# A change to a kernel

A Trainium2 kernel in Tile for eight cores. Each change is traced through the code before it is run; then its result is given, and at the end why.

## The inputs

From the reference program:

~~~python
kernel_name = 'mk_flamingo_gated_d1_seqx_r4_69a3da'
~~~

The reference program's inputs, by name, type and shape, before any split over the cores:

~~~text
x: bfloat16 [8, 256, 1024]
ctx_4096: bfloat16 [8, 256, 1024]
g_xattn: bfloat16 [1]
g_ffn: bfloat16 [1]
L0_xattn_Wt: bfloat16 [256, 256]
L0_xattn_Wp: bfloat16 [256, 256]
L0_xattn_Wg: bfloat16 [256, 256]
L0_xattn_Wz: bfloat16 [256, 32]
L0_xattn_gn_w: bfloat16 [256]
L0_xattn_gn_b: bfloat16 [256]
L0_ffn_A_w: bfloat16 [512, 1024]
L0_ffn_B_w: bfloat16 [1024, 512]
L0_ffn_Wq_w: bfloat16 [16, 1024]
L0_ffn_keys: bfloat16 [64, 16]
~~~

## The kernel

This version passes the check below. Parts that the changes do not touch are left out, as marked.

~~~python
import concourse.bass as bass
from concourse import mybir
from concourse.libnrt import PhysicalAddress, get_dma_mask_from_physical, logical_to_physical_core_id
FP32 = mybir.dt.float32
BF16 = mybir.dt.bfloat16
ACT = mybir.ActivationFunctionType
ALU = mybir.AluOpType
ET = mybir.EngineType
# ... lines 9 to 34 stand in the diff
        "x": (AX, None, None),
        "ctx_4096": (AX, None, None),
        "L0_ffn_A_w": (AX, None),
        "L0_ffn_B_w": (AX, None),
    }
def kernel(tc, ins, outs):
    nc = tc.nc
    out = outs[0]
    x_d = ins["x"][0]
    c_d = ins["ctx_4096"][0]
    v, s, g, te = nc.vector, nc.scalar, nc.gpsimd, nc.tensor
    HS = [slice(0, H), slice(H, D)]
    with tc.sbuf_pool(name="cst", bufs=1) as cp, tc.psum_pool(name="pa", bufs=7) as pa, tc.psum_pool(
        name="pw", bufs=1
    ) as pw:
        def ps(name, dt=FP32):
            return pa.tile([P, 512 if dt == FP32 else 1024], dt, name=name, tag="a")
        def sb(name, shape, dt=FP32):
            return cp.tile(shape, dt, name=name)
        def flat(t):
            return t.rearrange("p a b -> p (a b)")
        x_s = sb("x_s", [P, 2, D], BF16)
        c_s = sb("c_s", [P, 2, D], BF16)
        wt_n = sb("wt_n", [P, 2, C], BF16)
        wz_n = sb("wz_n", [P, 2, 32], BF16)
        wp_n = sb("wp_n", [P, 2, C], BF16)
        wg_n = sb("wg_n", [P, 2, C], BF16)
        a_n = sb("a_n", [80, D], BF16)
        amn = sb("amn", [80, 1])
        amb = sb("amb", [80, P], BF16)
        b_n = sb("b_n", [P, N], BF16)
# ... lines 66 to 73 stand in the diff
        wu = sb("wu", [P, H], BF16)
        ident = sb("ident", [P, P], BF16)
        identf = sb("identf", [P, P])
        grp = sb("grp", [P, P])
        dum = sb("dum", [P, 2])
# ... lines 79 to 94 stand in the diff
            g.memset(identf[:], 0.0)
            g.affine_select(out=identf[:], in_=identf[:], compare_op=ALU.not_equal, fill=1.0, base=0,
                            pattern=[[-1, P]], channel_multiplier=1)
            g.tensor_copy(out=ident[:], in_=identf[:])
            with nc.allow_non_contiguous_dma(reason="tiny"):
                g.dma_start(out=gts[:, 0:1], in_=ins["g_xattn"][:].partition_broadcast(P))
# ... lines 101 to 106 stand in the diff
            v.memset(keys_n[:, 0:64], 0.0)
            v.memset(grp[:], 0.0)
            for i in range(4):
                v.memset(grp[32 * i : 32 * i + 32, 32 * i : 32 * i + 32], 1.0 / 32.0)
            v.memset(cT[:, :, C : C + 1], 0.25)
            tiles = {}
            ops = {}
            def op(f):
                ops[f.__name__] = f
                return f
            def ev(name, dst, src):
                (s.copy if name in ON_ACT else v.tensor_copy)(out=dst, in_=src)
            def rpow(dst, src):
                g.tensor_tensor(out=dst, in0=src, in1=mhalf[:, 0 : dst.shape[1]], op=ALU.pow)
            def new(name, dt=FP32):
                tiles[name] = ps(name, dt)
                return tiles[name]
            def transp(name, n, src, rows=P, width=P):
                pt = new(name, BF16)
                for j in range(n):
                    te.transpose(pt[:, j * width : j * width + width], src(j), ident[0:width, 0:width])
                return pt
            def oct(pt):
                return pt[:].rearrange("p (a b) -> p a b", a=8)
            warm_t = pw.tile([P, H], FP32, name="warm_t", tag="w")
            def fill(n):
                for i in range(n):
                    te.matmul(warm_t[:], lhsT=wu[:, 0:P], rhs=wu[:], start=True, stop=True)
            def small(name, shape, dt=FP32):
                if name not in tiles:
                    tiles[name] = sb(name, shape, dt)
                return tiles[name]
            x1 = sb("x1", [P, 2, D], BF16)
# ... lines 140 to 155 stand in the diff
            def wzt():
                transp("wzt", 2, lambda j: wzb[:, j, :])
            @op
            def wzte():
                s.activation(out=flat(wzT[:]), in_=tiles["wzt"][:, 0:256], func=ACT.Copy, scale=32.0)
            @op
            def wc():
                pt = new("wc")
                for ct in range(2):
                    for ot in range(2):
                        te.matmul(pt[:, ct * C + ot * P : ct * C + ot * P + P],
                                  lhsT=wt_n[:, ot, ct * P : ct * P + P], rhs=wzT[:, ot, :], start=True, stop=True)
            @op
            def wce():
                ev("wce", flat(wcT_[:]), tiles["wc"][:])
            @op
            def wpp():
                transp("wpp", 4, lambda j: wp_n[:, j % 2, (j // 2) * P : (j // 2) * P + P])
            @op
            def wpTe():
                ev("wpTe", flat(wpT_[:]), tiles["wpp"][:, 0:512])
            @op
            def asum():
                if "asum" in ON_ACT:
                    s.activation(out=flat(x1[:])[0:80, 0:D], in_=a_n[:], func=ACT.Copy, scale=1.0 / D, accum_out=amn[:])
                else:
                    v.tensor_scalar(out=flat(x1[:])[0:80, 0:D], in0=a_n[:], scalar1=1.0 / D, scalar2=0.0, op0=ALU.mult,
                                    op1=ALU.add, accum_out=amn[:])
            @op
            def ac():
                v.tensor_scalar(out=amb[:], in0=wu[0:80, 0:P], scalar1=amn[:], scalar2=None, op0=ALU.subtract)
            @op
            def aS():
                pt = new("aS")
                for j in range(8):
                    te.matmul(pt[:, j * 64 : j * 64 + 64], lhsT=a_n[0:64, j * P : j * P + P], rhs=ident[0:64, 0:64],
                              start=True, stop=False)
                    te.matmul(pt[:, j * 64 : j * 64 + 64], lhsT=amb[0:64, :], rhs=ident[0:64, 0:64], start=False,
# ... lines 194 to 200 stand in the diff
                te.transpose(pt[0:80, 0:E], keys_n[:], ident[0:E, 0:E])
            @op
# ... lines 203 to 247 stand in the diff
                cc.wait_inc(cc.sems[-2], 16, acquire=[a_r[:]])
            @op
            def bS():
                transp("bS", 4, lambda j: b_n[:, j * P : j * P + P])
            @op
            def bSe():
                ev("bSe", flat(b_m[:]), tiles["bS"][:, 0:512])
            @op
            def bc3():
                cc.remote_dma_broadcast_einops(b_r[:].rearrange("p r a b -> p r (a b)"), flat(b_m[:]),
                                               remote_sem=cc.sems[-1], repeat="R p f -> S p R f")
                cc.wait_inc(cc.sems[-1], 16, acquire=[b_r[:]])
            def wcT(ct, t):
                return wcT_[:, ct, t * P : t * P + P]
            def wpT(ct, t):
                return wpT_[:, ct, t * P : t * P + P]
            wgT = sb("wgT", [P, 2, C], BF16)
            @op
            def wgp():
                transp("wgp", 4, lambda j: wg_n[:, j % 2, (j // 2) * P : (j // 2) * P + P])
            @op
            def wgTe():
                ev("wgTe", flat(wgT[:]), tiles["wgp"][:, 0:512])
            tg = sb("tg", [P, 2])
# ... lines 272 to 275 left out
            rx = sb("rx", [P, 2])
# ... lines 277 to 281 left out
            def tgop():
                s.activation(out=tg[:], in_=gts[:], func=ACT.Tanh)
            @op
            def S():
                pt = new("S")
                for t in range(2):
                    for dt in range(8):
                        te.matmul(pt[:, t : t + 1], lhsT=cT[:, dt, t * P : t * P + P], rhs=cT[:, dt, C : C + 1],
                                  start=(dt == 0), stop=(dt == 7))
            @op
            def Sse():
                v.tensor_scalar(out=cmn[:], in0=tiles["S"][:, 0:2], scalar1=4.0 / D, scalar2=None, op0=ALU.mult)
                v.tensor_copy(out=Ss[:], in_=tiles["S"][:, 0:2])
            @op
            def SSg():
                g.tensor_copy(out=SS[:, :, 0], in_=Ss[:])
                g.tensor_tensor(out=SS[:, :, 1], in0=Ss[:], in1=SS[:, :, 0], op=ALU.subtract)
            @op
# ... lines 300 to 313 stand in the diff
            @op
            def summ():
                pt = new("G")
                for k in range(2):
                    for t in range(2):
                        for ct in range(2):
                            te.matmul(pt[:, 4 * k + 2 * t : 4 * k + 2 * t + 2],
                                      lhsT=wcT(ct, t) if k else wgT[:, ct, t * P : t * P + P],
                                      rhs=SS[:, ct, :], start=(ct == 0), stop=(ct == 1))
            @op
            def suma():
                v.tensor_copy(out=flat(Gs[:]), in_=tiles["G"][:, 0:8])
            @op
            def sumb():
                v.tensor_tensor(out=G1[:], in0=Gs[:, :, 0], in1=Gs[:, :, 1], op=ALU.add)
            @op
            def sumc():
                v.tensor_scalar(out=ust[:, :, 0], in0=G1[:, 2:4], scalar1=4.0 / D, scalar2=None, op0=ALU.mult)
            at = sb("at", [P, 2])
            na = sb("na", [P, 2])
            junk = sb("junk", [P, C], BF16)
            gwh = sb("gwh", [P, 2])
            rc0 = sb("rc0", [P, 2])
            dmu = sb("dmu", [P, 2])
            sc = sb("sc", [P, 2])
            ck = sb("ck", [P, 2])
            @op
            def gates():
# ... lines 342 to 344 left out
            def gates2():
                v.tensor_scalar(out=rc0[:], in0=gnwb[:, 1, :], scalar1=tg[:, 0:1], scalar2=None, op0=ALU.mult)
                v.tensor_scalar(out=tf[:], in0=tg[:, 1:2], scalar1=2.0, scalar2=None, op0=ALU.mult)
            sq = sb("sq", [P, D], BF16)
            var = sb("var", [P, 2, 2])
            vsum = sb("vsum", [P, 2])
            r2 = sb("r2", [P, 2])
            def per_tile(t):
                tsl = slice(t * P, t * P + P)
                T = str(t)
                x1T = sb("x1T" + T, [P, 8, P], BF16)
                zg = sb("zg" + T, [P, N], BF16)
                zT = sb("zT" + T, [P, 4, P], BF16)
                y = sb("y" + T, [P, D], BF16)
                tiles["y" + T] = y
# ... lines 360 to 366 stand in the diff
                rs = sb("rs" + T, [P, 1])
                m8 = sb("m8" + T, [P, 16])
# ... lines 369 to 374 stand in the diff
                def o(name):
                    def deco(fn):
                        ops[name] = fn
                        return fn
                    return deco
                @o("xTp" + T)
                def _():
                    transp("xTp" + T, 8, lambda j: x_s[:, t, j * P : j * P + P])
                @o("cTp" + T)
                def _():
                    transp("cTp" + T, 8, lambda j: c_s[:, t, j * P : j * P + P])
                def half_ops(h):
                    k = T + str(h)
                    d4 = slice(4 * h, 4 * h + 4)
                    def quad(pt):
                        return pt[:, HS[h]].rearrange("p (a b) -> p a b", a=4)
                    @o("xT" + k + "e")
                    def _():
                        ev("xT" + k + "e", xT[:, d4, tsl], quad(tiles["xTp" + T]))
                    @o("cT" + k + "e")
                    def _():
                        ev("cT" + k + "e", cT[:, d4, tsl], quad(tiles["cTp" + T]))
                    @o("M" + k)
                    def _():
                        pt = new("M" + T) if h == 0 else tiles["M" + T]
                        for dt in range(4 * h, 4 * h + 4):
                            te.matmul(pt[:, 0 : C + 1], lhsT=xT[:, dt, tsl], rhs=cT[:, dt, :], start=(dt == 0),
                                      stop=(dt == 7))
# ... lines 403 to 405 left out
                def _():
                    for h in range(2):
                        v.bn_stats(out=xbn[:, t, 6 * h : 6 * h + 6], in_=x_s[:, t, HS[h]])
                @o("ag" + T)
                def _():
                    v.bn_aggr(out=xmv[:, t, :], in_=xbn[:, t, :])
                    v.tensor_scalar(out=xve[:, t : t + 1], in0=xmv[:, t, 1:2], scalar1=1e-5, scalar2=None,
                                    op0=ALU.add)
                @o("rx" + T)
                def _():
                    rpow(rx[:, t : t + 1], xve[:, t : t + 1])
                def h_ops(h):
                    @o("hc" + T + str(h))
                    def _():
                        hch, ch, xh = hc[:, t, HS[h]], c_s[:, t, HS[h]], x_s[:, t, HS[h]]
                        if "hc" + T + str(h) in ON_POOL:
                            g.tensor_tensor(out=hch, in0=ch, in1=tg[:, 0:1].to_broadcast([P, H]), op=ALU.mult)
                            g.tensor_tensor(out=hch, in0=hch, in1=xh, op=ALU.add)
                        else:
                            v.scalar_tensor_tensor(out=hch, in0=ch, scalar=tg[:, 0:1], in1=xh, op0=ALU.mult,
                                                   op1=ALU.add)
                h_ops(0)
                h_ops(1)
                @o("mh" + T)
                def _():
                    src = tiles["M" + T][:, 0 : C + 1]
                    if "mh" + T in ON_ACT:
                        s.activation(out=mh[:, t, :], in_=src, func=ACT.Identity, scale=rx[:, t : t + 1])
                    else:
                        v.tensor_scalar(out=mh[:, t, :], in0=src, scalar1=rx[:, t : t + 1], scalar2=None,
                                        op0=ALU.mult)
                def u_ops(h):
                    k = T + str(h)
                    @o("u" + k)
                    def _():
                        pt = new("u" + k)
                        for ct in range(2):
                            te.matmul(pt[:], lhsT=wcT(ct, t), rhs=c_s[:, ct, HS[h]], start=(ct == 0), stop=(ct == 1))
                    @o("usq" + k)
# ... lines 445 to 502 stand in the diff
                                           op0=ALU.mult, op1=ALU.mult, accum_out=at[:, t : t + 1])
                @o("na" + T)
                def _():
                    v.scalar_tensor_tensor(out=na[:, t : t + 1], in0=tiles["T1" + T][:, C : C + 1],
                                           scalar=G1[:, t : t + 1], in1=at[:, t : t + 1], op0=ALU.mult,
                                           op1=ALU.subtract)
                @o("gu" + T)
                def _():
                    pt = new("gp" + T)
                    te.matmul(pt[:, 0:3], lhsT=grp[:], rhs=ust[:, t, :], start=True, stop=True)
                @o("gva" + T)
                def _():
                    v.tensor_scalar(out=gjk[:], in0=tiles["gp" + T][:, 1:3], scalar1=1.0, scalar2=0.0, op0=ALU.mult,
                                    op1=ALU.add, accum_out=gus[:, 1:2])
                @o("gvb" + T)
                def _():
                    v.tensor_copy(out=gus[:, 0:1], in_=tiles["gp" + T][:, 0:1])
                @o("gvc" + T)
                def _():
                    v.scalar_tensor_tensor(out=gvr[:], in0=gus[:, 0:1], scalar=gus[:, 0:1], in1=gus[:, 1:2],
                                           op0=ALU.mult, op1=ALU.subtract)
                @o("gvd" + T)
                def _():
# ... lines 526 to 534 stand in the diff
                @o("sab" + T)
                def _():
                    v.tensor_tensor(out=aw[:], in0=ga_(), in1=gwh[:, t : t + 1], op=ALU.mult)
                @o("sac" + T)
                def _():
                    v.tensor_scalar(out=av[:], in0=av[:], scalar1=ga_(), scalar2=1e-5, op0=ALU.mult, op1=ALU.add)
                @o("rs" + T)
                def _():
                    rpow(rs[:], av[:])
                @o("sb" + T)
                def _():
                    v.tensor_tensor(out=sc[:, t : t + 1], in0=aw[:], in1=rs[:], op=ALU.mult)
                @o("rwa" + T)
                def _():
                    v.tensor_scalar(out=dmu[:, t : t + 1], in0=gus[:, 0:1], scalar1=sc[:, t : t + 1], scalar2=-1.0,
                                    op0=ALU.mult, op1=ALU.mult)
# ... lines 551 to 609 stand in the diff
                @o("vs" + T)
                def _():
                    v.scalar_tensor_tensor(out=vst, in0=var[:, t, 0:1], scalar=1e-5, in1=var[:, t, 1:2], op0=ALU.add,
                                           op1=ALU.add)
                @o("r2" + T)
                def _():
# ... lines 616 to 625 stand in the diff
                    v.max(out=m8[:, 8:16], in_=s1[:])
# ... lines 627 to 642 stand in the diff
                @o("f" + T)
                def _():
                    v.tensor_tensor(out=f[:], in0=f[:], in1=rt[:], op=ALU.mult)
                def g_ops(h):
                    k = T + str(h)
                    zsl, esl = slice(h * C, h * C + C), slice(h * 32, h * 32 + 32)
                    @o("zg" + k)
                    def _():
# ... lines 651 to 665 stand in the diff
                            pt = tiles["o" + k] if k == "00" or j else new("o" + k)
                            for nt in range(2 * j, 2 * j + 2):
                                te.matmul(pt[:], lhsT=zT[:, nt, :], rhs=b_r[:, 4 * h : 4 * h + 4, nt, :],
                                          start=(k != "00" and nt == 0), stop=(nt == 3))
                    o_part(0)
                    o_part(1)
                    if k == "00":
                        @o("res" + k)
                        def _():
                            te.matmul(new("o" + k)[:], lhsT=ident[:], rhs=x1[:, t, HS[h]], start=True, stop=False)
                    else:
                        @o("y" + k)
                        def _():
                            v.scalar_tensor_tensor(out=y[:, HS[h]], in0=tiles["o" + k][:], scalar=ck[:, t : t + 1],
                                                   in1=x1[:, t, HS[h]], op0=ALU.add, op1=ALU.add)
                    def y_part(j):
                        name = "y" + k + str(j)
                        cols = slice(h * H + j * C, h * H + j * C + C)
                        src = slice(j * C, j * C + C)
                        @o(name)
                        def _():
                            if name in ON_ACT:
                                s.activation(out=y[:, cols], in_=tiles["o" + k][:, src], func=ACT.Identity,
                                             bias=ck[:, t : t + 1])
                            else:
                                v.tensor_scalar(out=y[:, cols], in0=tiles["o" + k][:, src],
                                                scalar1=ck[:, t : t + 1], scalar2=None, op0=ALU.add)
                    if k == "00":
                        y_part(0)
                        y_part(1)
                g_ops(0)
                g_ops(1)
            per_tile(0)
# ... lines 699 to 706 stand in the diff
                    root = PhysicalAddress.from_phys(
# ... lines 708 to 728 stand in the diff
~~~

## The check

Each version is built for the chip and then run in the instruction-level simulator with its race detector on. The run must end, and the outputs must be finite and agree with the reference within bounds. A version can fail by a data race, a semaphore race, a deadlock, NaN or inf, wrong values, a read of memory that it has not written, or a refusal by the build. The simulator fills memory that was never written with NaN and refuses most reads of bytes that still belong to an earlier tile. Tile gives a tile its slot at its first write; tiles of one tag take their slots in the order in which the code first writes them, while other ready work may be reordered; a deadlock over slots is found when the kernel is built.

## Change 1, to the kernel above

~~~diff
--- before.py
+++ after.py
@@ -9,26 +9,24 @@
 P = 128
 C, D, N, E, R = 256, 1024, 512, 64, 8
 H = 512
-CHUNKS = [(0, 0, 512), (0, 512, 1024), (1, 0, 512), (1, 512, 1024)]
 AX = ("core_a", "core_b", "hbm")
 ORDER = """
-fill.5 bn0 xTp0 xTp1 xT01e bn1 xT00e cTp0 xT10e ag0 cTp1 cT00e wzbg xT11e cT10e fill.1 wpp ag1 rx0 cT01e M10
-cT11e tgop rx1 wpTe kt wzt S kte hc01 wzte wgp asum M00 Sse gates wc wgTe SSg M11 gates2 wce hc10 hc00 M01 mh1
-u01 hh0 mh0 ac summ u00 uh01 usq01 T10 uh00 hmg usq00 suma sumb RR sumc at0 gu0 RRe na0 aS gvb0 gva0 gvc0 ga0
-aSe gvd0 crx coh0 coa0 saa0 cod0 sab0 sac0 coc0 bc2 coe0 cob0 rs0 cof0 u10 cRe xRe hc11 sb0 She u11 usq10 x101
-T11 vsa0 x103 usq11 vsb0 x100 x102 Su gu1 at1 Sue xq00 vsc0 bS gvb1 na1 xq00e r20 gva1 xq03 spx0 ga1 gvc1 bSe
-mx0 gvd1 xq01 mr0 xq02 saa1 z00 xq01e my0 bc3 sac1 xq02e ms0 sab1 rs1 rt0 z01 xq03e mk0 sm0 z02 ex0 sb1 x110
-res00 rc0 bma1 z030 f0 x111 xq10 z031 zg00 xq10e xq11 zg01 xq11e zq00 z10 rwa0 bmb1 zq00e x112 var10 zq01 x113
-o000 zq01e spx1 var11 xq12 mx1 o001 mr1 rwb0 xq12e o010 vs1 y001 y000 r21 xq13 my1 o011 ms1 xq13e g0 mk1 rwa1
-z11 sm1 y01 ex1 z12 rc1 rt1 g1 z130 f1 rwb1 z131 zg10 zg11 fill.1 zq10 zq10e zq11 zq11e o100 o101 o110 y10
-o111 g2 y11 g3
+fill.5 bn0 xTp0 xTp1 xT00e bn1 cTp0 xT10e xT01e cTp1 wzbg cT00e cT10e wzt wpp tgop cT11e xT11e M00 ag0 wzte
+cT01e M10 ag1 asum wc hc01 S rx1 M11 gates rx0 Sse wce hc11 M01 SSg mh1 wgp hmg wpTe mh0 u01 hc00 wgTe ml0 u00
+usq01 ml1 summ T1h0 ac usq00 suma kt T1l0 sumb sumc aS kte at0 gu0 na0 qk aSe T1h1 gva0 gvb0 qke ga0 gvc0 bS
+bc2 gvd0 T1l1 saa0 bSe u11 sac0 sab0 at1 rs0 u10 gates2 usq11 hc10 sb0 na1 x100 usq10 ga1 x101 fill.1 gu1 xq00
+gvb1 gva1 xq00e0 bma0 xq01 gvc1 xq00e1 bc3 bmb0 sab1 res00 gvd1 var01 xq01e1 xq01e0 saa1 sp00 sac1 sp01 var00
+rwa0 z001 rs1 mx0 rwb0 mr0 z000 sm0 my0 vs0 sb1 ms0 z010 r20 x110 x111 ex0 xq10 z011 ge0 xq10e1 rt0 xq10e0 rc0
+xq11 bma1 f0 zg00 z101 xq11e0 xq11e1 bmb1 zg01 zq00 var10 sp10 sp11 zq00e zq01 o000 var11 zq01e rwa1 mx1 o001
+mr1 sm1 vs1 rwb1 o010 r21 y000 y001 o011 my1 g0 rt1 ex1 ms1 z100 ge1 y01 z110 rc1 z111 g1 f1 zg10 zg11 fill.1
+zq10 zq10e zq11 zq11e o100 o101 o110 y10 o111 g2 y11 g3
 """.split()
 ON_ACT = set("""
-RRe Sue aSe asum bSe cRe cT00e cT01e mh1 wce wpTe xT00e xT01e xT10e xT11e xq00e xq01e xq02e xq03e xq10e xq11e
-xq12e xq13e y000 zq00e zq11e
+aSe asum bSe cT00e kte mh1 wce wgTe wpTe xT00e xT01e xT10e xT11e xq00e0 xq00e1 xq10e0 xq10e1 xq11e0 xq11e1
+y001 zq11e
 """.split())
 ON_POOL = set("""
-hc10 hc11
+hc00 hc10
 """.split())
 def input_shard_spec():
     return {
@@ -66,8 +64,9 @@
         gnwb = sb("gnwb", [P, 2, 2], BF16)
         gts = sb("gts", [P, 2], BF16)
         keys_n = sb("keys_n", [E, 80], BF16)
-        a_m = sb("a_m", [P, 512], BF16)
-        a_r = sb("a_r", [P, 8, 512], BF16)
+        a_m = sb("a_m", [P, 576], BF16)
+        a_r = sb("a_r", [P, 8, 576], BF16)
+        wq_n = sb("wq_n", [80, P], BF16)
         b_m = sb("b_m", [P, 4, P], BF16)
         b_r = sb("b_r", [P, 8, 4, P], BF16)
         recv = sb("recv", [P, 8, 2, D], BF16)
@@ -79,16 +78,21 @@
         mhalf = sb("mhalf", [P, 2])
         xT = sb("xT", [P, 8, C], BF16)
         cT = sb("cT", [P, 8, C + 1], BF16)
-        with tc.collective(replica_groups=[list(range(8))], shared_outs=[a_r[:], b_r[:], recv[:]], sems=4 * len(CHUNKS) + 2) as cc, tc.manual_schedule():
+        with tc.collective(replica_groups=[list(range(8))], shared_outs=[a_r[:], b_r[:], recv[:]], sems=18) as cc, tc.manual_schedule():
             dma = nc.sync.dma_start
+            def load(dst, nm):
+                dma(out=dst[:], in_=ins["L0_xattn_" + nm][:].rearrange("(t p) c -> p t c", p=P))
             for t in range(2):
                 dma(out=x_s[:, t, :], in_=x_d[t * P : (t + 1) * P, :])
             for t in range(2):
                 dma(out=c_s[:, t, :], in_=c_d[t * P : (t + 1) * P, :])
-            for dst, nm in ((wz_n, "Wz"), (wt_n, "Wt"), (wp_n, "Wp"), (wg_n, "Wg")):
-                dma(out=dst[:], in_=ins["L0_xattn_" + nm][:].rearrange("(t p) c -> p t c", p=P))
+            load(wz_n, "Wz")
+            load(wt_n, "Wt")
+            load(wp_n, "Wp")
+            load(wg_n, "Wg")
             dma(out=a_n[0:64, :], in_=ins["L0_ffn_A_w"][:])
             dma(out=b_n[:], in_=ins["L0_ffn_B_w"][:])
+            pid = g.partition_id()
             v.memset(wu[:], 0.0)
             v.memset(dum[:], 0.0)
             s.activation(out=dum[:], in_=dum[:], func=ACT.Exp)
@@ -101,6 +105,7 @@
                 g.dma_start(out=gts[:, 1:2], in_=ins["g_ffn"][:].partition_broadcast(P))
                 g.dma_start(out=keys_n[:, 64:80], in_=ins["L0_ffn_keys"][:])
                 g.dma_start(out=a_n[64:80, :], in_=ins["L0_ffn_Wq_w"][:])
+                g.dma_start(out=wq_n[64:80, :], in_=ins["L0_ffn_Wq_w"][:, bass.ds(pid * P, P)])
                 g.dma_start(out=gnwb[:, 0, :], in_=ins["L0_xattn_gn_w"][:].rearrange("(t p) -> p t", p=P))
                 g.dma_start(out=gnwb[:, 1, :], in_=ins["L0_xattn_gn_b"][:].rearrange("(t p) -> p t", p=P))
             v.memset(mhalf[:], -0.5)
@@ -140,16 +145,12 @@
             wzb = sb("wzb", [P, 2, P], BF16)
             wzT = sb("wzT", [P, 2, P], BF16)
             wcT_ = sb("wcT_", [P, 2, C], BF16)
-            wpT_ = sb("wpT_", [P, 2, C])
+            wpT_ = sb("wpT_", [P, 2, C], BF16)
             keysT = sb("keysT", [80, E], BF16)
-            wR = sb("wR", [P, 8, E], BF16)
-            cRs = sb("cRs", [P, 2, E], BF16)
-            Sh = sb("Sh", [P, 2, E])
-            Sus = sb("Sus", [P, 2, E])
             @op
             def wzbg():
                 for ot in range(2):
-                    g.tensor_tensor(out=wzb[:, ot, :].rearrange("p (a b) -> p a b", a=4),
+                    v.tensor_tensor(out=wzb[:, ot, :].rearrange("p (a b) -> p a b", a=4),
                                     in0=grp[:].rearrange("p (a b) -> p a b", a=4),
                                     in1=wz_n[:, ot, :].unsqueeze(1).to_broadcast([P, 4, 32]), op=ALU.mult)
             @op
@@ -194,7 +195,7 @@
                               stop=True)
             @op
             def aSe():
-                ev("aSe", a_m[:], tiles["aS"][:, 0:512])
+                ev("aSe", a_m[:, 0:512], tiles["aS"][:, 0:512])
             @op
             def kt():
                 pt = new("kt", BF16)
@@ -203,45 +204,13 @@
             def kte():
                 ev("kte", keysT[64:80, :], tiles["kt"][64:80, 0:E])
             @op
-            def RR():
-                pt = new("RR")
-                for dt in range(8):
-                    te.matmul(pt[:, dt * E : dt * E + E], lhsT=a_n[64:80, dt * P : dt * P + P], rhs=keysT[64:80, :],
-                              start=True, stop=False)
-                    te.matmul(pt[:, dt * E : dt * E + E], lhsT=amb[64:80, :], rhs=keysT[64:80, :], start=False,
-                              stop=True)
-            @op
-            def RRe():
-                ev("RRe", flat(wR[:]), tiles["RR"][:])
-            @op
-            def crx():
-                pt = new("cx")
-                for k, src in enumerate((cT, xT)):
-                    for t in range(2):
-                        o_ = (2 * k + t) * E
-                        for dt in range(8):
-                            te.matmul(pt[:, o_ : o_ + E], lhsT=src[:, dt, t * P : t * P + P], rhs=wR[:, dt, :],
-                                      start=(dt == 0), stop=(dt == 7))
-            @op
-            def cRe():
-                ev("cRe", flat(cRs[:]), tiles["cx"][:, 0 : 2 * E])
-            @op
-            def xRe():
-                v.tensor_copy(out=flat(Sh[:]), in_=tiles["cx"][:, 2 * E : 4 * E])
-            @op
-            def She():
-                v.scalar_tensor_tensor(out=flat(Sh[:]), in0=tiles["cx"][:, 0 : 2 * E], scalar=tg[:, 0:1],
-                                       in1=flat(Sh[:]), op0=ALU.mult, op1=ALU.add)
-            @op
-            def Su():
-                pt = new("Su")
-                for t in range(2):
-                    for ct in range(2):
-                        te.matmul(pt[:, t * E : t * E + E], lhsT=wcT(ct, t), rhs=cRs[:, ct, :], start=(ct == 0),
-                                  stop=(ct == 1))
-            @op
-            def Sue():
-                ev("Sue", flat(Sus[:]), tiles["Su"][:, 0 : 2 * E])
+            def qk():
+                pt = new("qk")
+                te.matmul(pt[:, 0:E], lhsT=wq_n[64:80, :], rhs=keysT[64:80, :], start=True, stop=False)
+                te.matmul(pt[:, 0:E], lhsT=amb[64:80, :], rhs=keysT[64:80, :], start=False, stop=True)
+            @op
+            def qke():
+                ev("qke", a_m[:, 512:576], tiles["qk"][:, 0:E])
             @op
             def bc2():
                 cc.remote_dma_broadcast_einops(a_r[:], a_m[:], remote_sem=cc.sems[-2], repeat="R p f -> S p R f")
@@ -300,14 +269,11 @@
             def hmg():
                 g.tensor_scalar(out=hm[:], in0=cmn[:], scalar1=tg[:, 0:1], scalar2=None, op0=ALU.mult)
                 g.tensor_tensor(out=hm[:], in0=hm[:], in1=xmv[:, :, 0], op=ALU.add)
-            mh = sb("mh", [P, 2, C + 1])
+            mh = sb("mh", [P, 2, C + 1], BF16)
+            ml = sb("ml", [P, 2, C + 1], BF16)
             hc = sb("hc", [P, 2, D], BF16)
             ujk = sb("ujk", [P, H], BF16)
-            ujk2 = sb("ujk2", [P, H], BF16)
             ust = sb("ust", [P, 2, 3])
-            uh = sb("uh", [P, 2])
-            hh = sb("hh", [P, 1])
-            co = sb("co", [P, 4])
             nb = sb("nb", [P, 2])
             Gs = sb("Gs", [P, 4, 2])
             G1 = sb("G1", [P, 4])
@@ -360,7 +326,6 @@
                 gus = sb("gus" + T, [P, 2])
                 gvr = sb("gvr" + T, [P, 1])
                 gjk = sb("gjk" + T, [P, 2])
-                sp = sb("sp" + T, [P, E])
                 rt = sb("rt" + T, [P, 1])
                 av = sb("av" + T, [P, 1])
                 aw = sb("aw" + T, [P, 1])
@@ -369,6 +334,7 @@
                 s1 = sb("s1" + T, [P, E])
                 s2 = sb("s2" + T, [P, E])
                 ex = sb("ex" + T, [P, E])
+                sm = sb("sm" + T, [P, E])
                 ge = sb("ge" + T, [P, E])
                 ss = sb("ss" + T, [P, 1])
                 f = sb("f" + T, [P, 1])
@@ -445,58 +411,56 @@
                     def _():
                         s.activation(out=ujk[:], in_=tiles["u" + k][:], func=ACT.Square, scale=1.0 / 32.0,
                                      accum_out=ust[:, t, 1 + h : 2 + h])
-                    @o("uh" + k)
-                    def _():
-                        v.scalar_tensor_tensor(out=ujk2[:], in0=tiles["u" + k][:], scalar=2.0 / D,
-                                               in1=hc[:, t, HS[h]], op0=ALU.mult, op1=ALU.mult,
-                                               accum_out=uh[:, h : h + 1])
-                def q_ops(q):
-                    k = T + str(q)
-                    h = q // 2
-                    cols = slice(q * C, q * C + C)
-                    d2 = (2 * q, 2 * q + 1)
                     @o("x1" + k)
                     def _():
-                        v.scalar_tensor_tensor(out=x1[:, t, cols],
-                                               in0=tiles["u" + T + str(h)][:, (q % 2) * C : (q % 2) * C + C],
-                                               scalar=sc[:, t : t + 1], in1=hc[:, t, cols], op0=ALU.mult,
-                                               op1=ALU.add)
+                        v.scalar_tensor_tensor(out=x1[:, t, HS[h]], in0=tiles["u" + k][:], scalar=sc[:, t : t + 1],
+                                               in1=hc[:, t, HS[h]], op0=ALU.mult, op1=ALU.add)
                     @o("xq" + k)
                     def _():
-                        pt = new("xq" + T, BF16) if q == 0 else tiles["xq" + T]
-                        for j in d2:
-                            te.transpose(pt[:, j * P : j * P + P], x1[:, t, j * P : j * P + P], ident[:])
+                        transp("xq" + k, 4, lambda j: x1[:, t, (4 * h + j) * P : (4 * h + j) * P + P])
+                    def x1T_evac(i):
+                        q = 2 * h + i
+                        @o("xq" + k + "e" + str(i))
+                        def _():
+                            ev("xq" + k + "e" + str(i), flat(x1T[:, 2 * q : 2 * q + 2, :]),
+                               tiles["xq" + k][:, i * C : i * C + C])
+                    x1T_evac(0)
+                    x1T_evac(1)
                     @o("xq" + k + "e")
                     def _():
-                        ev("xq" + k + "e", flat(x1T[:, 2 * q : 2 * q + 2, :]), tiles["xq" + T][:, cols])
-                    def z_part(name, halves):
-                        @o(name)
+                        ev("xq" + k + "e", flat(x1T[:, 4 * h : 4 * h + 4, :]), tiles["xq" + k][:, 0:H])
+                    @o("sp" + k)
+                    def _():
+                        pt = new("sp" + T) if h == 0 else tiles["sp" + T]
+                        for dt in range(4 * h, 4 * h + 4):
+                            te.matmul(pt[:, 0:E], lhsT=x1T[:, dt, :], rhs=a_r[:, dt, 512:576], start=(dt == 0),
+                                      stop=(dt == 7))
+                    def z_part(c):
+                        @o("z" + k + str(c))
                         def _():
-                            for c in halves:
-                                zk = "z" + T + "ab"[c]
-                                pt = new(zk) if q == 0 else tiles[zk]
-                                for dt in d2:
-                                    te.matmul(pt[:, 0:C], lhsT=x1T[:, dt, :],
-                                              rhs=a_r[:, 4 * c : 4 * c + 4, dt * 64 : dt * 64 + 64],
-                                              start=(dt == 0), stop=(dt == 7))
-                    if q < 3:
-                        z_part("z" + k, (0, 1))
-                    else:
-                        z_part("z" + k + "0", (0,))
-                        z_part("z" + k + "1", (1,))
-                for q in range(4):
-                    q_ops(q)
-                @o("spx" + T)
-                def _():
-                    v.scalar_tensor_tensor(out=sp[:], in0=Sus[:, t, :], scalar=sc[:, t : t + 1], in1=Sh[:, t, :],
-                                           op0=ALU.mult, op1=ALU.add)
+                            zk = "z" + T + "ab"[c]
+                            pt = new(zk) if h == 0 else tiles[zk]
+                            for dt in range(4 * h, 4 * h + 4):
+                                te.matmul(pt[:, 0:C], lhsT=x1T[:, dt, :],
+                                          rhs=a_r[:, 4 * c : 4 * c + 4, dt * 64 : dt * 64 + 64],
+                                          start=(dt == 0), stop=(dt == 7))
+                    z_part(0)
+                    z_part(1)
                 u_ops(0)
                 u_ops(1)
-                @o("T1" + T)
-                def _():
-                    pt = new("T1" + T)
-                    for ct in range(2):
-                        te.matmul(pt[:, 0 : C + 1], lhsT=wpT(ct, t), rhs=mh[:, ct, :], start=(ct == 0), stop=(ct == 1))
+                @o("ml" + T)
+                def _():
+                    v.scalar_tensor_tensor(out=ml[:, t, :], in0=tiles["M" + T][:, 0 : C + 1],
+                                           scalar=rx[:, t : t + 1], in1=mh[:, t, :], op0=ALU.mult, op1=ALU.subtract)
+                def t1_ops(k, w):
+                    @o("T1" + k + T)
+                    def _():
+                        pt = new("T1" + T) if k == "h" else tiles["T1" + T]
+                        for ct in range(2):
+                            te.matmul(pt[:, 0 : C + 1], lhsT=wpT(ct, t), rhs=w[:, ct, :],
+                                      start=(k == "h" and ct == 0), stop=(k == "l" and ct == 1))
+                t1_ops("h", mh)
+                t1_ops("l", ml)
                 @o("at" + T)
                 def _():
                     v.scalar_tensor_tensor(out=junk[:], in0=tiles["T1" + T][:, 0:C], scalar=64.0, in1=wg_n[:, t, :],
@@ -526,9 +490,9 @@
                     v.tensor_scalar(out=gvr[:], in0=gvr[:], scalar1=0.0, scalar2=-0.25, op0=ALU.min, op1=ALU.mult)
                 @o("ga" + T)
                 def _():
-                    te.matmul(tiles["gp" + T][:, 4:5], lhsT=grp[:], rhs=na[:, t : t + 1], start=True, stop=True)
+                    te.matmul(new("ga" + T)[:, 0:1], lhsT=grp[:], rhs=na[:, t : t + 1], start=True, stop=True)
                 def ga_():
-                    return tiles["gp" + T][:, 4:5]
+                    return tiles["ga" + T][:, 0:1]
                 @o("saa" + T)
                 def _():
                     v.tensor_tensor(out=av[:], in0=ga_(), in1=gvr[:], op=ALU.mult)
@@ -551,59 +515,23 @@
                 @o("rwb" + T)
                 def _():
                     v.tensor_tensor(out=ck[:, t : t + 1], in0=dmu[:, t : t + 1], in1=rc0[:, t : t + 1], op=ALU.add)
-                @o("hh" + T)
-                def _():
-                    s.activation(out=sq[:], in_=hc[:, t, :], func=ACT.Square, scale=1.0 / 32.0, accum_out=hh[:])
                 um = ust[:, t, 0:1]
                 hmt = hm[:, t : t + 1]
-                @o("coa" + T)
-                def _():
-                    v.tensor_tensor(out=co[:, 0:1], in0=ust[:, t, 1:2], in1=ust[:, t, 2:3], op=ALU.add)
-                @o("cob" + T)
-                def _():
-                    v.tensor_tensor(out=co[:, 1:2], in0=uh[:, 0:1], in1=uh[:, 1:2], op=ALU.add)
-                @o("coh" + T)
-                def _():
-                    v.tensor_scalar(out=co[:, 2:3], in0=hh[:], scalar1=1e-5, scalar2=None, op0=ALU.add)
-                @o("coc" + T)
-                def _():
-                    v.scalar_tensor_tensor(out=co[:, 2:3], in0=hmt, scalar=hmt, in1=co[:, 2:3], op0=ALU.mult,
-                                           op1=ALU.subtract)
-                @o("cod" + T)
-                def _():
-                    v.tensor_scalar(out=co[:, 3:4], in0=um, scalar1=hmt, scalar2=2.0, op0=ALU.mult, op1=ALU.mult)
-                @o("coe" + T)
-                def _():
-                    v.scalar_tensor_tensor(out=co[:, 0:1], in0=um, scalar=um, in1=co[:, 0:1], op0=ALU.mult,
-                                           op1=ALU.subtract)
-                @o("cof" + T)
-                def _():
-                    v.tensor_tensor(out=co[:, 1:2], in0=co[:, 3:4], in1=co[:, 1:2], op=ALU.subtract)
                 @o("bma" + T)
                 def _():
-                    v.scalar_tensor_tensor(out=nb[:, 0:1], in0=um, scalar=sc[:, t : t + 1], in1=hmt, op0=ALU.mult,
+                    v.scalar_tensor_tensor(out=nb[:, t : t + 1], in0=um, scalar=sc[:, t : t + 1], in1=hmt, op0=ALU.mult,
                                            op1=ALU.add)
                 @o("bmb" + T)
                 def _():
-                    v.tensor_scalar(out=nb[:, 1:2], in0=nb[:, 0:1], scalar1=-1.0 / 32.0, scalar2=None, op0=ALU.mult)
+                    v.tensor_scalar(out=nb[:, t : t + 1], in0=nb[:, t : t + 1], scalar1=-1.0 / 32.0, scalar2=None, op0=ALU.mult)
                 def var_ops(h):
                     @o("var" + T + str(h))
                     def _():
                         s.activation(out=sq[:, HS[h]], in_=x1[:, t, HS[h]], func=ACT.Square, scale=1.0 / 32.0,
-                                     bias=nb[:, 1:2], accum_out=var[:, t, h : h + 1])
+                                     bias=nb[:, t : t + 1], accum_out=var[:, t, h : h + 1])
                 var_ops(0)
                 var_ops(1)
-                st = sc[:, t : t + 1]
                 vst = vsum[:, t : t + 1]
-                @o("vsa" + T)
-                def _():
-                    v.tensor_scalar(out=vst, in0=co[:, 0:1], scalar1=st, scalar2=co[:, 1:2], op0=ALU.mult, op1=ALU.add)
-                @o("vsb" + T)
-                def _():
-                    v.tensor_scalar(out=vst, in0=vst, scalar1=st, scalar2=co[:, 2:3], op0=ALU.mult, op1=ALU.add)
-                @o("vsc" + T)
-                def _():
-                    v.tensor_scalar(out=vst, in0=vst, scalar1=-1.0, scalar2=1e-5, op0=ALU.mult, op1=ALU.max)
                 @o("rt" + T)
                 def _():
                     v.tensor_tensor(out=rt[:], in0=r2[:, t : t + 1], in1=tf[:], op=ALU.mult)
@@ -616,10 +544,10 @@
                     rpow(r2[:, t : t + 1], vsum[:, t : t + 1])
                 @o("mx" + T)
                 def _():
-                    v.max(out=m8[:, 0:8], in_=sp[:])
+                    v.max(out=m8[:, 0:8], in_=tiles["sp" + T][:, 0:E])
                 @o("mr" + T)
                 def _():
-                    v.match_replace(out=s1[:], in_to_replace=m8[:, 0:8], in_values=sp[:],
+                    v.match_replace(out=s1[:], in_to_replace=m8[:, 0:8], in_values=tiles["sp" + T][:, 0:E],
                                     imm_value=-3e38)
                 @o("my" + T)
                 def _():
@@ -627,16 +555,17 @@
                 @o("ms" + T)
                 def _():
                     v.match_replace(out=s2[:], in_to_replace=m8[:, 8:16], in_values=s1[:], imm_value=-3e38)
-                @o("mk" + T)
-                def _():
-                    v.tensor_scalar(out=s2[:], in0=s2[:], scalar1=-2.9e38, scalar2=-1e30, op0=ALU.is_gt, op1=ALU.mult)
                 @o("sm" + T)
                 def _():
-                    v.scalar_tensor_tensor(out=ge[:], in0=sp[:], scalar=m8[:, 0:1], in1=s2[:], op0=ALU.subtract,
-                                           op1=ALU.add)
+                    v.tensor_scalar(out=sm[:], in0=tiles["sp" + T][:, 0:E], scalar1=m8[:, 0:1], scalar2=None,
+                                    op0=ALU.subtract)
                 @o("ex" + T)
                 def _():
-                    s.activation(out=ex[:], in_=ge[:], func=ACT.Exp, scale=r2[:, t : t + 1], accum_out=ss[:])
+                    s.activation(out=ex[:], in_=sm[:], func=ACT.Exp, scale=r2[:, t : t + 1])
+                @o("ge" + T)
+                def _():
+                    v.scalar_tensor_tensor(out=ge[:], in0=s2[:], scalar=-2.9e38, in1=ex[:], op0=ALU.is_le,
+                                           op1=ALU.mult, accum_out=ss[:])
                 @o("rc" + T)
                 def _():
                     v.reciprocal(out=f[:], in_=ss[:])
@@ -651,15 +580,13 @@
                         v.scalar_tensor_tensor(
                             out=zg[:, zsl].rearrange("p (e r) -> p e r", r=R),
                             in0=tiles["z" + T + "ab"[h]][:, 0:C].rearrange("p (e r) -> p e r", r=R), scalar=f[:],
-                            in1=ex[:, esl].unsqueeze(2).to_broadcast([P, 32, R]), op0=ALU.mult, op1=ALU.mult)
+                            in1=ge[:, esl].unsqueeze(2).to_broadcast([P, 32, R]), op0=ALU.mult, op1=ALU.mult)
                     @o("zq" + k)
                     def _():
-                        pt = new("zq" + T, BF16) if h == 0 else tiles["zq" + T]
-                        for j in range(2 * h, 2 * h + 2):
-                            te.transpose(pt[:, j * P : j * P + P], zg[:, j * P : j * P + P], ident[:])
+                        transp("zq" + k, 2, lambda j: zg[:, (2 * h + j) * P : (2 * h + j) * P + P])
                     @o("zq" + k + "e")
                     def _():
-                        ev("zq" + k + "e", flat(zT[:, 2 * h : 2 * h + 2, :]), tiles["zq" + T][:, zsl])
+                        ev("zq" + k + "e", flat(zT[:, 2 * h : 2 * h + 2, :]), tiles["zq" + k][:, 0:C])
                     def o_part(j):
                         @o("o" + k + str(j))
                         def _():
@@ -699,8 +626,8 @@
             per_tile(1)
             GROUPS = [(1,), (2, 4), (3, 5), (6, 7)]
             GROUP_OF = {r: i for i, grp_ in enumerate(GROUPS) for r in grp_}
-            def gather(t, c0, c1, n):
-                rows, cols = slice(t * P, t * P + P), slice(c0, c1)
+            def gather(t, h):
+                rows = slice(t * P, t * P + P)
                 y = tiles["y" + str(t)]
                 for arm in tc.SwitchCoreId([ET.Pool, ET.SP]):
                     rank = arm.logical % 8
@@ -708,21 +635,26 @@
                         logical_to_physical_core_id(arm.logical - rank, arm.node_id_4, trn_type="TRN2"))
                     if rank:
                         mask = get_dma_mask_from_physical(arm.pa.phys, root.phys)
-                        cc.remote_dma(recv[:, rank, t, cols], y[:, cols], remote_sem=cc.sems[4 * n + GROUP_OF[rank]],
-                                      pid=root.pnc, routing_id=root.rid, dma_engine_mask=mask)
+                        cc.remote_dma(recv[:, rank, t, HS[h]], y[:, HS[h]],
+                                      remote_sem=cc.sems[8 * t + 4 * h + GROUP_OF[rank]], pid=root.pnc,
+                                      routing_id=root.rid, dma_engine_mask=mask)
                     else:
-                        cc.wait_entry_barrier(synchronizes=[recv[:, :, t, cols]])
-                        dma(out=out[0, rows, cols], in_=y[:, cols])
-                        for i, ranks in enumerate(GROUPS):
+                        def others(k, i):
+                            ranks = GROUPS[i]
                             rk = slice(ranks[0], ranks[-1] + 1, max(1, ranks[-1] - ranks[0]))
-                            cc.wait_inc(cc.sems[4 * n + i], sum(16 if r < 4 else 8 for r in ranks),
-                                        acquire=[recv[:, r, t, cols] for r in ranks])
-                            dma(out=out[rk, rows, cols].rearrange("b p d -> p b d"), in_=recv[:, rk, t, cols])
-            for n, (t, c0, c1) in enumerate(CHUNKS):
-                ops["g" + str(n)] = lambda t=t, c0=c0, c1=c1, n=n: gather(t, c0, c1, n)
+                            cc.wait_inc(cc.sems[8 * t + 4 * k + i], sum(16 if r < 4 else 8 for r in ranks),
+                                        acquire=[recv[:, r, t, HS[k]] for r in ranks])
+                            dma(out=out[rk, rows, HS[k]].rearrange("b p d -> p b d"), in_=recv[:, rk, t, HS[k]])
+                        cc.wait_entry_barrier(synchronizes=[recv[:, :, t, HS[h]]])
+                        dma(out=out[0, rows, HS[h]], in_=y[:, HS[h]])
+                        for k, i in ((0, 0), (0, 1)) if h == 0 else ((0, 2), (0, 3), (1, 0), (1, 1), (1, 2), (1, 3)):
+                            others(k, i)
+            for t in range(2):
+                for h in range(2):
+                    ops["g" + str(2 * t + h)] = lambda t=t, h=h: gather(t, h)
             for name in ORDER:
                 if name[0:5] == "fill.":
                     fill(int(name[5:]))
                 else:
                     ops.pop(name)()
-            assert all(n[0:2] in ("hc", "hp", "hq", "uh", "hh", "co", "bm", "va", "vs") for n in ops), ops.keys()
+            assert all(n[0:2] in ("hp", "hq", "xq") for n in ops), ops.keys()
~~~

### Trace

1. Hunks in order.
 - ORDER, ON_ACT and ON_POOL are rewritten, which moves the first writes of tag "a" (7 one-bank slots).
 - `a_m`/`a_r` grow from 512 to 576 columns. `wq_n` [80,128] is new.
 - `sems=18` becomes a literal. `load`, `pid` and one Pool DMA into `wq_n` are added.
 - `wpT_` becomes bf16. `wR, cRs, Sh, Sus` go. `wzbg` moves to VectorE.
 - RR, crx, She and Su are replaced by `qk`/`qke`.
 - `mh` becomes bf16 and `ml` is added. `uh, hh, co` go.
 - x1 and its transposes go by halves, and `sp` becomes a PSUM tile.
 - T1 splits into h and l parts, and `ga` gets its own bank.
 - `nb` is indexed by t. The analytic variance is removed.
 - The mask moves after the exponential (`sm`, `ge`). `zq` gets one tile per half.
 - `gather` loses its chunk arguments and delays some waits. The final assert narrows.

2. Semaphores. Old index is 4n+i with n=2t+h; new is `8 * t + 4 * h + GROUP_OF[rank]`. These are equal: t=0,h=0 gives 0..3 and t=1,h=1 gives 12..15. `sems[-2]` and `sems[-1]` are 16 and 17, so 18 is the old 4*4+2. No index is shared.

3. Could the delayed waits miss a chunk? g0 (h=0) waits on sems 0 and 1. g1 waits on (0,2),(0,3),(1,0..3) = 2,3,4..7. g2 takes 8,9 and g3 takes 10..15. All 16 are waited on once, with sums 16, 24, 24, 16. In g1, `HS[0]` of `recv` is read after g0's `wait_entry_barrier(synchronizes=[recv[:, :, t, HS[h]]])` for h=0 and after each `acquire`. Nothing a sender needs follows rank 0's waits: after g0 the order has no Pool compute (r21 stands before g0). This closes.

4. Names. Does each ORDER word exist once, and does the rest satisfy the assert? The z ops are `"z" + k + str(c)`: 001,000,010,011,101,100,110,111, all eight. The halves of xq evacuate as 00e0,00e1,01e1,01e0,10e1,10e0,11e0,11e1. T1h0,T1l0,T1h1,T1l1, ml0, ml1, qk, qke, sp00..sp11, ge0, ge1, four `var`, four `zg` and eight `o` are all listed. The unpopped ones are xq00e, xq01e, xq10e, xq11e, which begin with "xq". The removed ops (hh, co*, vsa, mk, spx) have no word left. No other printed op is unlisted.

5. Writers before readers, tile 0.
 - M00 reads `cT[:, dt, :]` for dt 0..3 over both t. cT00e, cT10e and xT00e precede it. M11 and M01 follow cT11e, cT01e, xT11e, xT01e.
 - wc follows wzte, and u01 follows wce. summ follows SSg, wgTe, wce.
 - T1h0 reads both rows of `mh`; mh1 and mh0 precede. T1l0 follows ml0 and ml1.
 - at0 and na0 follow T1l0 and sumb. gu0 reads `ust[:, 0, :]` after sumc, usq01, usq00.
 - ga0 follows na0; saa0 follows gvd0; sac0, rs0, sb0 then x100.
 - gates2 precedes rwb0 and rt0. bma0, bmb0, var01, var00, vs0, r20, ex0 are in order.
 - ge0 follows ms0 and ex0; zg00 follows z010, f0, ge0.

 `gates` now stands before Sse; its body is left out, so whether it reads `cmn` cannot be decided.

6. Tile 1 in the same way. gu1 follows usq11 and usq10. saa1 follows gvd1 and ga1. x110 follows sb1 and hc10. z101 reads x1T tiles 0..3 after xq10e1 and xq10e0. sp11, z110, z111 follow xq11e0/e1. mx1 follows sp11. zg10 follows f1, z110, and zg11 follows z111. y10 follows o101 and rwb1.

7. Can 7 slots jam? Live tiles in program order:
 - xTp0,xTp1,cTp0 = 3. xT01e frees xTp0; cTp1, wzt, wpp bring 5.
 - After cT11e and xT11e come M0 (4), then wzte and cT01e leave wpp,M0. M1, wc, S bring 5.
 - Sse and wce free two, wgp makes 4, wpTe frees one, u01 makes 4.
 - wgTe and ml0 free two, u00 makes 3, ml1 frees M1. G and T10 make 4; suma frees G; kt and aS make 5.
 - kte frees kt; gp0 5; na0 frees T10; qk 5; aSe frees aS; T11 5. gva0, gvb0, qke leave u00,u01,T11; ga0 and bS make 5.
 - bSe frees bS, u11 5, sab0 frees ga0, u10 5. na1 and x100 free two; ga1 4; x101 frees u01; gp1 4; xq00 5; gva1 frees gp1; xq01 5.
 - After xq00e1, o00 makes 5. After the xq01 evacuations sp0 5. sac1 frees ga1; z0b 5, z0a 6 (u10,u11,o00,sp0,z0b,z0a).
 - sm0, x110, x111 leave o00,z0a,z0b. Afterwards at most 4.

 The peak is 6 of 7, so every first write finds a slot freed by an earlier instruction.

8. `qk`. `wq_n[64:80, :]` is 16 by 128 and `keysT[64:80, :]` 16 by 64, both starting at partition 64. The only rows of `wq_n` read are the 16 that `g.dma_start(out=wq_n[64:80, :], ...)` writes. The column window is `bass.ds(pid * P, P)`: pid 0 gives 0..127, 3 gives 384..511, 7 gives 896..1023, inside D=1024. `amb[64:80]` subtracts the row mean, as RR did. `qke` writes `a_m[:, 512:576]` before bc2, so rank dt's block holds hidden rows 128dt.., which `a_r[:, dt, 512:576]` pairs with `x1T[:, dt, :]`. Whether `partition_id()` numbers the cores 0..7 like `R` is not printed.

9. PSUM accumulation. The Trainium skill's PSUM page says a later `first_mm` in the same bank and quadrant clears another open group's bits. Do T1h and T1l break, with kt between? T1h starts at ct=0 and T1l continues in the same tile; kt writes another tile, hence another bank. `sp0`, `z0a` and `z0b` each hold one group with start at dt 0 and stop at dt 7, in separate tiles. `ga` no longer shares `gp`. Closed.

10. Operand legality.
 - `ml` takes one PSUM input (M) and one SBUF input (`mh`); its scalar is SBUF.
 - `v.max`, `match_replace` and `sm` each take their one tensor stream from PSUM, with `m8` in SBUF. The same page permits one PSUM tensor input and exempts the match pair.
 - `wzbg` and `ge` are SBUF only. Pool's hc00 touches only `c_s, tg, x_s, hc`.
 - `mh[:, 1, :]` starts at byte 514, a multiple of 2. T1's operands are now both bf16.
 - `ge` accumulates to fp32 `ss`, as `at` does.

11. Does the masking change values? `s2` holds -3e38 at the 16 largest, so `is_le -2.9e38` is 1 there and `ex` is kept, 0 elsewhere. `sm` is at most 0, so with r2 positive Exp stays in (0,1], and `ss` includes the maximum's 1. `zg` now reads `ge`, not the unmasked `ex`. No infinity arises.

12. Variance. `nb[:, t]` = -(um*sc+hm)/32, and Square with scale 1/32 summed over 1024 columns gives the mean squared deviation, which `vs` adds with 1e-5. Per-t columns give bmb1 another column than the one var0 reads. `mh+ml` keeps about 16 bits of M*rx; `wpT_` in bf16 copies a bf16 transpose, so nothing is lost. Scores from bf16 `x1` may swap a near-tied 16th key, a small weight; the bound is not printed.

13. Reuse. `asum` scribbles on `x1[0:80, 0, :]` in ACT before x100 writes it, and only `amn` is kept. All 576 columns of `a_m` are written before bc2, and `acquire=[a_r[:]]` covers the new ones. The removed buffers have no reader left.

14. No fault follows from the printed lines. The riskiest new access is the read of `a_r[:, dt, 512:576]`, closed by `qke` before bc2 and by `acquire=[a_r[:]]`. What remains is the rank numbering of `pid`, the unseen `gates` body and the tolerance. The forecast is a pass.

Verdict before the run: it passes the check (chance of passing: 84 in 100).

### Result

The version passed the check.

## Why change 1 passed

A near version read memory that it had not written, or went out of bounds:

~~~text
concourse.bass_interp.WorkerFailure: Worker process crashed during simulation: 2 (exit code 1), 3 (exit code 1), 4 (exit code 1), 5 (exit code 1), 6 (exit code 1), 7 (exit code 1), 8 (exit code 1)
Worker 2 raised RuntimeError: Attempt to read data for sbuf tensor y0_211 (id: 73) accessed memory that's uninitialized
(The other workers' errors are in this exception's `raised`, and on stderr.)
~~~

From that version to this one:

~~~diff
--- before.py
+++ after.py
@@ -12,20 +12,20 @@
 AX = ("core_a", "core_b", "hbm")
 ORDER = """
-fill.5 bn0 xTp0 xTp1 xT01e xT00e ag0 cTp0 xT11e xT10e cTp1 cT00e rx0 wzbg tgop cT10e cT11e wzt hc00 wpp bn1
-wzte M00 cT01e wc M10 asum wpTe S ag1 M01 hc01 wce rx1 wgp Sse M11 mh0 wgTe SSg u00 gates2 mh1 hc10 ml0 u01 ac
-usq00 ml1 T1h0 usq01 summ T1l0 suma kt aS sumb kte sumc at0 hmg gu0 gates na0 qk aSe T1h1 gvb0 gva0 qke ga0
-gvc0 u10 bc2 gvd0 saa0 T1l1 sac0 sab0 usq10 bS rs0 at1 u11 bSe na1 sb0 usq11 x100 bc3 hc11 x101 fill.2 gu1
-xq00 res00 gvb1 gva1 xq00e0 bma0 xq01 gvc1 xq00e1 bmb0 ga1 gvd1 var00 xq01e0 xq01e1 saa1 fill.1 sp00 sab1 sac1
-sp01 var01 rwa0 z000 rs1 mx0 mr0 z001 sm0 my0 vs0 sb1 ms0 z010 r20 x110 x111 ex0 xq10 z011 ge0 xq10e1 rt0
-xq10e0 rc0 xq11 bma1 f0 zg00 z100 xq11e1 xq11e0 bmb1 zg01 zq00 var10 sp10 sp11 zq00e zq01 rwa1 mx1 o000 var11
-zq01e sm1 rwb1 mr1 o001 rwb0 vs1 o010 r21 y001 y000 o011 my1 g0 ex1 rt1 ms1 z110 ge1 y01 z101 rc1 z111 f1 zg10
-zg11 fill.1 zq10 zq10e zq11 zq11e o100 o101 o110 y10 o111 y11 g1
+fill.5 bn0 xTp0 xTp1 xT00e bn1 cTp0 xT10e xT01e cTp1 wzbg cT00e cT10e wzt wpp tgop cT11e xT11e M00 ag0 wzte
+cT01e M10 ag1 asum wc hc01 S rx1 M11 gates rx0 Sse wce hc11 M01 SSg mh1 wgp hmg wpTe mh0 u01 hc00 wgTe ml0 u00
+usq01 ml1 summ T1h0 ac usq00 suma kt T1l0 sumb sumc aS kte at0 gu0 na0 qk aSe T1h1 gva0 gvb0 qke ga0 gvc0 bS
+bc2 gvd0 T1l1 saa0 bSe u11 sac0 sab0 at1 rs0 u10 gates2 usq11 hc10 sb0 na1 x100 usq10 ga1 x101 fill.1 gu1 xq00
+gvb1 gva1 xq00e0 bma0 xq01 gvc1 xq00e1 bc3 bmb0 sab1 res00 gvd1 var01 xq01e1 xq01e0 saa1 sp00 sac1 sp01 var00
+rwa0 z001 rs1 mx0 rwb0 mr0 z000 sm0 my0 vs0 sb1 ms0 z010 r20 x110 x111 ex0 xq10 z011 ge0 xq10e1 rt0 xq10e0 rc0
+xq11 bma1 f0 zg00 z101 xq11e0 xq11e1 bmb1 zg01 zq00 var10 sp10 sp11 zq00e zq01 o000 var11 zq01e rwa1 mx1 o001
+mr1 sm1 vs1 rwb1 o010 r21 y000 y001 o011 my1 g0 rt1 ex1 ms1 z100 ge1 y01 z110 rc1 z111 g1 f1 zg10 zg11 fill.1
+zq10 zq10e zq11 zq11e o100 o101 o110 y10 o111 g2 y11 g3
 """.split()
 ON_ACT = set("""
-aSe asum bSe cT00e cT01e cT11e kte mh0 mh1 wce xT01e xT11e xq00e0 xq00e1 xq10e0 xq10e1 xq11e0 xq11e1 y001
-zq10e zq11e
+aSe asum bSe cT00e kte mh1 wce wgTe wpTe xT00e xT01e xT10e xT11e xq00e0 xq00e1 xq10e0 xq10e1 xq11e0 xq11e1
+y001 zq11e
 """.split())
 ON_POOL = set("""
-hc00 hc10 hc11
+hc00 hc10
 """.split())
 def input_shard_spec():
@@ -627,5 +627,5 @@
             GROUPS = [(1,), (2, 4), (3, 5), (6, 7)]
             GROUP_OF = {r: i for i, grp_ in enumerate(GROUPS) for r in grp_}
-            def gather(t, n):
+            def gather(t, h):
                 rows = slice(t * P, t * P + P)
                 y = tiles["y" + str(t)]
@@ -636,28 +636,21 @@
                     if rank:
                         mask = get_dma_mask_from_physical(arm.pa.phys, root.phys)
-                        for h in range(2):
-                            cc.remote_dma(recv[:, rank, t, HS[h]], y[:, HS[h]],
-                                          remote_sem=cc.sems[8 * t + 4 * h + GROUP_OF[rank]], pid=root.pnc,
-                                          routing_id=root.rid, dma_engine_mask=mask)
+                        cc.remote_dma(recv[:, rank, t, HS[h]], y[:, HS[h]],
+                                      remote_sem=cc.sems[8 * t + 4 * h + GROUP_OF[rank]], pid=root.pnc,
+                                      routing_id=root.rid, dma_engine_mask=mask)
                     else:
-                        def own(h):
-                            dma(out=out[0, rows, HS[h]], in_=y[:, HS[h]])
-                        def others(h, i):
+                        def others(k, i):
                             ranks = GROUPS[i]
                             rk = slice(ranks[0], ranks[-1] + 1, max(1, ranks[-1] - ranks[0]))
-                            cc.wait_inc(cc.sems[8 * t + 4 * h + i], sum(16 if r < 4 else 8 for r in ranks),
-                                        acquire=[recv[:, r, t, HS[h]] for r in ranks])
-                            dma(out=out[rk, rows, HS[h]].rearrange("b p d -> p b d"), in_=recv[:, rk, t, HS[h]])
-                        cc.wait_entry_barrier(synchronizes=[recv[:, :, t, :]])
-                        own(0)
-                        others(0, 0)
-                        others(0, 1)
-                        own(1)
-                        others(0, 2)
-                        others(0, 3)
-                        for i in range(4):
-                            others(1, i)
-            ops["g0"] = lambda: gather(0, 0)
-            ops["g1"] = lambda: gather(1, 1)
+                            cc.wait_inc(cc.sems[8 * t + 4 * k + i], sum(16 if r < 4 else 8 for r in ranks),
+                                        acquire=[recv[:, r, t, HS[k]] for r in ranks])
+                            dma(out=out[rk, rows, HS[k]].rearrange("b p d -> p b d"), in_=recv[:, rk, t, HS[k]])
+                        cc.wait_entry_barrier(synchronizes=[recv[:, :, t, HS[h]]])
+                        dma(out=out[0, rows, HS[h]], in_=y[:, HS[h]])
+                        for k, i in ((0, 0), (0, 1)) if h == 0 else ((0, 2), (0, 3), (1, 0), (1, 1), (1, 2), (1, 3)):
+                            others(k, i)
+            for t in range(2):
+                for h in range(2):
+                    ops["g" + str(2 * t + h)] = lambda t=t, h=h: gather(t, h)
             for name in ORDER:
                 if name[0:5] == "fill.":
~~~

The easiest break is in the gather: each `g` op sends part of `y`, and its place in ORDER decides whether those bytes are written first.

The near version's `gather(t, n)` sent both halves from one op, through `for h in range(2):` around `cc.remote_dma(recv[:, rank, t, HS[h]], y[:, HS[h]], ...)`. Its ORDER runs `y001 y000 o011 my1 g0 ex1 rt1 ms1 z110 ge1 y01`, so `g0` read `y[:, HS[1]]` of tile 0 before `y01` wrote it. The message names tensor `y0_211` and memory "that's uninitialized". Seven workers, 2 to 8, crashed, which fits the `if rank:` arm with its seven sending ranks. The message names no instruction, but only `g0` reads tile 0's `y`, and `y001` and `y000` fill half 0 before it, so the refused read is that of `HS[1]`.

Here `gather(t, h)` sends only `HS[h]`. The order is `y000 y001 o011 my1 g0`, then `y01 z110 rc1 z111 g1`, then `y10 o111 g2 y11 g3`. Each half is therefore written before its send. For half 0 of tile 0 the two quarters `y000` and `y001` both precede `g0`. Rank 0's `dma(out=out[0, rows, HS[h]], in_=y[:, HS[h]])` follows the same split.

The deciding rule, that a read of never-written memory is refused, comes from the check's statement and from the message.

On a chip. No chip run of this version is shown, and a pass in the simulator leaves that open.

The trace in hindsight. The pass was called without the check that mattered most: steps 3, 5 and 6 never compare `g0` to `g3` with the `y` op that fills the half each one sends. Step 3 covers rank 0's waits and its reads of `recv`, not what the senders read, and step 6 stops at `y10`. Step 14 named the `a_r` read as the riskiest access, while the near run failed on `y0`.

Recounts agree: the slot peak is 6 of 7, all 16 chunk semaphores are awaited once, and the sums are 16, 24, 24, 16.

The pass settles for the simulator the doubts left open: `pid` numbering in step 8, the unprinted `gates` body in step 5, and the tolerance in step 12.

To carry over. When a change regroups sends into halves or moves them in an explicit issue order, check for every send that each op writing the slice it reads stands earlier in that order.
